# Two-layer gated cross-attention transformer with mixture-of-experts feed-forward blocks

A Trainium2 kernel in raw Bass, and a series of changes to it. Each change is traced through the code, then its result is given.

`flamingo` runs a chain of stages: a setup block, bias splitting, a first normalisation, attention and token blocks, then routing, expert matrix products and a weighted combine, with the second layer repeating the steps from attention on, using rotary attention. The residual `X`, the normalised rows `Y` and small constants such as `ident`, `identb`, `before` and `ones` stay in SBUF for the whole kernel, while many other buffers belong to one stage. Inside a stage each engine has its own program, and semaphores counted by `then_inc` and `wait_ge` order DMAs (16 per transfer) and compute instructions (1 each). Each stage takes its semaphores from `stage_semaphores`, which on exit clears and frees them and then runs `nc.all_engine_barrier()`. The setup block loads constants and gates, zeroes `xd0` and `xd1` in DRAM, and stores the key bias to `key_off`.

## The inputs

The reference program's inputs, by name, type and shape:

~~~text
x: float32 [8, 256, 256]
ctx_1024: float32 [8, 256, 256]
mask_1x1xSxS2_ik0: int32 [1, 1, 256, 256]
mask_1x1xSxS2_if1: int32 [1, 1, 256, 256]
mask_BxS2_bf1: bool [8, 256]
g_xattn: float32 [2]
g_ffn: float32 [2]
L0_xattn_m1_wq: float32 [256, 256]
L0_xattn_m1_bq: float32 [256]
L0_xattn_m1_wk: float32 [256, 256]
L0_xattn_m1_bk: float32 [256]
L0_xattn_m1_wv: float32 [256, 256]
L0_xattn_m1_bv: float32 [256]
L0_xattn_m1_wo: float32 [256, 256]
L0_xattn_m1_bo: float32 [256]
L0_xattn_ln1_g: float32 [256]
L0_xattn_ln1_b: float32 [256]
L0_xattn_m2_wq: float32 [256, 256]
L0_xattn_m2_bq: float32 [256]
L0_xattn_m2_wk: float32 [256, 256]
L0_xattn_m2_bk: float32 [256]
L0_xattn_m2_wv: float32 [256, 256]
L0_xattn_m2_bv: float32 [256]
L0_xattn_m2_wo: float32 [256, 256]
L0_xattn_m2_bo: float32 [256]
L0_xattn_ln2_g: float32 [256]
L0_xattn_ln2_b: float32 [256]
L0_xattn_ff_w1: float32 [256, 1024]
L0_xattn_ff_b1: float32 [1024]
L0_xattn_ff_w2: float32 [1024, 256]
L0_xattn_ff_b2: float32 [256]
L0_xattn_ln3_g: float32 [256]
L0_xattn_ln3_b: float32 [256]
L0_ffn_W1: float32 [8, 256, 1024]
L0_ffn_b1: float32 [8, 1024]
L0_ffn_W2: float32 [8, 1024, 256]
L0_ffn_b2: float32 [8, 256]
L0_ffn_Wg: float32 [256, 8]
L0_ffn_bg: float32 [8]
L1_xattn_Wq: float32 [256, 256]
L1_xattn_bq: float32 [256]
L1_xattn_Wkv: float32 [256, 512]
L1_xattn_bkv: float32 [512]
L1_xattn_Wo: float32 [256, 256]
L1_xattn_bo: float32 [256]
L1_ffn_router_W: float32 [256, 8]
L1_ffn_router_b: float32 [8]
L1_ffn_W1: float32 [8, 256, 1024]
L1_ffn_b1: float32 [8, 1024]
L1_ffn_W2: float32 [8, 1024, 256]
L1_ffn_b2: float32 [8, 256]
~~~

## The kernel

This version passes the check below. Parts that the changes do not touch are left out, as marked.

~~~python
import concourse.bass as bass
from concourse import mybir
from contextlib import ExitStack, contextmanager
F32 = mybir.dt.float32
BF16 = mybir.dt.bfloat16
I32 = mybir.dt.int32
U32 = mybir.dt.uint32
U8 = mybir.dt.uint8
ACT = mybir.ActivationFunctionType
ALU = mybir.AluOpType
AXX = mybir.AxisListType.X
P = 128
B, SEQ, D = 8, 256, 256
H = 16
DK = D // H
NU = SEQ // P
NC = D // P
T = B * SEQ
NT = T // P
FF = 1024
NF = FF // P
NE = 8
EPS = 1e-5
NEG = -1.0e9
OFF = -1.0e30
Q_PARTS = (0, 0, 1, 0, 1, 2)
K_PARTS = (0, 1, 0, 2, 1, 0)
ROWS = len(Q_PARTS) * DK
ROW_KEY = ROWS
ROW_MAX = ROWS + 1
ROWS_ALL = ROWS + 3
VW = DK + 1
QUADS = H // 4
@contextmanager
def stage_semaphores(nc, tag):
    taken = []
    def sem(n):
        taken.append(nc.alloc_semaphore(f"{tag}_{n}"))
        return taken[-1]
    yield sem
    nc.clear_and_free_semaphores(taken)
    nc.all_engine_barrier()
NORM_STEPS = 8
def norm_tiles(sb):
    return {"stats": sb("stats", [P, NU, 6]), "mv": sb("mv", [P, NU, 2]), "ve": sb("ve", [P, NU]), "std": sb("std", [P, NU]),
            "r0": sb("r0", [P, NU]), "r1": sb("r1", [P, NU]), "r2": sb("r2", [P, NU]), "r3": sb("r3", [P, NU]), "rstd": sb("rstd", [P, NU])}
def norm_rows(nc, dve, x, y, t, step, std_done, n, waited):
# ... lines 48 to 65 left out
    for u in range(NU):
        ins = nc.vector.tensor_scalar(y[:, u, :], x[:, u, :], t["mv"][:, u, 0:1], t["rstd"][:, u:u + 1],
                                      ALU.subtract, ALU.mult)
    return ins
def norm_root(nc, act, t, step, std_done, n):
    act.wait_ge(step, NORM_STEPS * n + 3)
    nc.scalar.activation(t["std"][:, :], t["ve"][:, :], ACT.Sqrt).then_inc(std_done, 1)
def sequence_rows(a, n):
    if len(a.shape) == 3 and a.shape[0] == B:
        return a[n].rearrange("(u p) d -> p u d", p=P)
    return a[:, bass.ds(n * NU, NU), :]
def first_norm(nc, x, X, Y):
    with ExitStack() as ctx:
        sb = lambda n, s, d=F32: ctx.enter_context(nc.sbuf_tensor(f"ln_{n}", s, d))
# ... lines 80 to 82 left out
        t = norm_tiles(sb)
        loaded, x_kept, stored = ([sem(f"{n}{p}") for p in range(2)] for n in ("loaded", "x_kept", "stored"))
        step, std_done, normed, waited, waited_sp = sem("step"), sem("std_done"), sem("normed"), sem("waited"), sem("waited_sp")
        block = ctx.enter_context(nc.Block())
        @block.sync
        def _(sp):
            def load(n, p):
                sp.dma_start(xb[:, p, :, :], sequence_rows(x, n)).then_inc(loaded[p], 16)
            load(0, 0)
            load(1, 1)
            with sp.Fori(0, B // 2 - 1) as j:
                for p in range(2):
                    n = 2 * j + p
                    sp.wait_ge(normed, n + 1)
                    sp.sem_inc(waited_sp, 1)
                    sp.dma_start(sequence_rows(Y, n), yb[:, p, :, :]).then_inc(stored[p], 16)
                    sp.dma_start(sequence_rows(X, n), xb[:, p, :, :]).then_inc(x_kept[p], 16)
                    sp.wait_ge(x_kept[p], 16 * (j + 1))
                    sp.sem_inc(waited_sp, 1)
                    load(n + 2, p)
            for p in range(2):
                n = B - 2 + p
                sp.wait_ge(normed, n + 1)
                sp.dma_start(sequence_rows(Y, n), yb[:, p, :, :]).then_inc(stored[p], 16)
                sp.dma_start(sequence_rows(X, n), xb[:, p, :, :]).then_inc(x_kept[p], 16)
            for p in range(2):
                sp.wait_ge(stored[p], 16 * (B // 2))
                sp.wait_ge(x_kept[p], 16 * (B // 2))
        @block.scalar
        def _(act):
            with act.Fori(0, B) as n:
                norm_root(nc, act, t, step, std_done, n)
        @block.vector
        def _(dve):
            def norm(n, p, k):
                dve.wait_ge(loaded[p], 16 * (k + 1))
                norm_rows(nc, dve, xb[:, p], yb[:, p], t, step, std_done, n, waited).then_inc(normed, 1)
            norm(0, 0, 0)
            norm(1, 1, 0)
            with dve.Fori(1, B // 2) as j:
                for p in range(2):
                    dve.wait_ge(stored[p], 16 * j)
                    norm(2 * j + p, p, j)
def mask_setup(nc, mask, ident, Bm, BmT, R, tag):
    with ExitStack() as ctx:
        sb = lambda n, s, d: ctx.enter_context(nc.sbuf_tensor(f"{tag}_{n}", s, d))
# ... lines 129 to 134 left out
        pT = [ctx.enter_context(nc.psum_tensor(f"{tag}_pT{k}", [P, 512], F32)) for k in range(2)]
        loaded, step, turned = sem("loaded"), sem("step"), sem("turned")
        block = ctx.enter_context(nc.Block())
        @block.sync
        def _(sp):
            sp.dma_start(mi[:, :, :], mask[0, 0].rearrange("(u p) k -> p u k", p=P)).then_inc(loaded, 16)
        @block.vector
        def _(dve):
            dve.wait_ge(loaded, 16)
            nc.vector.tensor_scalar(keep[:, :, :], mi[:, :, :], 0.0, None, ALU.not_equal).then_inc(step, 1)
            dve.wait_ge(step, 1)
            nc.vector.tensor_reduce(rowkeep[:, :], keep[:, :, :], AXX, ALU.max).then_inc(step, 1)
            dve.wait_ge(step, 2)
            nc.vector.tensor_scalar(bias[:, :, :], keep[:, :, :], 1.0, -NEG, ALU.subtract, ALU.mult).then_inc(step, 1)
            dve.wait_ge(step, 3)
            for u in range(NU):
                nc.vector.tensor_scalar(Bm[:, u * SEQ:(u + 1) * SEQ], bias[:, u, :], rowkeep[:, u:u + 1], None, ALU.mult)
                nc.vector.tensor_scalar(keep[:, u, :], bias[:, u, :], rowkeep[:, u:u + 1], None, ALU.mult)
                ins = nc.vector.tensor_scalar(rowtile[:, u, :], bias[:, u, 0:P], 0.0, rowkeep[:, u:u + 1], ALU.mult, ALU.add)
            ins.then_inc(step, 1)
            dve.wait_ge(turned, 1)
            nc.vector.tensor_copy(BmT[:, :], pT[0][:, :])
            nc.vector.tensor_copy(R[:, :], pT[1][:, 0:SEQ])
        @block.tensor
        def _(pe):
            pe.wait_ge(step, 4)
            for kt in range(NU):
                for u in range(NU):
                    nc.tensor.transpose(pT[0][:, kt * SEQ + u * P:kt * SEQ + (u + 1) * P],
                                        keep[:, u, kt * P:(kt + 1) * P], ident[:, :])
            for u in range(NU):
                ins = nc.tensor.transpose(pT[1][:, u * P:(u + 1) * P], rowtile[:, u, :], ident[:, :])
            ins.then_inc(turned, 1)
def attention(nc, tag, c, src, ctx_in, w, out_ao, mask=None, rope=None):
    cross = ctx_in is not None
    masked = mask is not None
    with ExitStack() as ctx:
        sb = lambda n, s, d=F32: ctx.enter_context(nc.sbuf_tensor(f"{tag}_{n}", s, d))
        sem = ctx.enter_context(stage_semaphores(nc, tag))
        pair = lambda n: [sem(n + "0"), sem(n + "1")]
        bank = lambda n: ctx.enter_context(nc.psum_tensor(f"{tag}_{n}", [P, 512], F32))
# ... lines 176 to 184 left out
        QS, KS = sb("QS", [P, 2, H, SEQ], BF16), sb("KS", [P, 2, H, SEQ], BF16)
        V = sb("V", [P, 2, NU, H * VW + 32])
        PT = sb("PT", [P, 4, NU * SEQ])
        OTS = sb("OTS", [P, 2, SEQ])
        AO = sb("AO", [P, 2, NU, D])
        rec = sb("rec", [P, NU, 4])
        mx = sb("mx", [P, NU, H])
        MQ = sb("MQ", [P, NU, 2 * H], BF16)
        MT = sb("MT", [2 * H, SEQ], BF16)
# ... lines 194 to 204 left out
        dram = lambda n, s: nc.dram_tensor(f"{tag}_{n}", s, BF16, kind="Internal").ap()
# ... lines 206 to 221 left out
        N_W = 6 + 4 * bool(rope) + 4 * bool(rope)
# ... lines 223 to 231 left out
        def _(sp):
# ... lines 233 to 236 left out
            def load_x(n, p, k):
                if not (isinstance(n, int) and n < 2):
                    wait(t_ready, n - 1)
                sp.dma_start(yb[:, p, :, :], sequence_rows(src, n)).then_inc(x_loaded[p], 16)
                if cross:
                    if not (isinstance(n, int) and n < 2):
                        wait(tc_ready, n - 1)
                    sp.dma_start(cin[:, p, :, :], sequence_rows(ctx_in, n)).then_inc(c_loaded[p], 16)
            def stack(n, p, k):
                if not (isinstance(n, int) and n < 2):
                    wait(pv_done, 16 * n - 12)
                elif isinstance(n, int) and n == 0:
                    wait(ready0, 1)
                for side, (parts, dram, dst, which) in enumerate(((pq, q_dram, QS, Q_PARTS), (pk, k_dram, KS, K_PARTS))):
                    wait(part3, 2 * n + 1 + side)
                    sp.dma_start(dram[p].rearrange("s (c r) t -> r s c t", r=P), parts[:, :, :, :]).then_inc(spread[side], 16)
                    wait(spread[side], 16 * (n + 1))
                    for r, part in enumerate(which):
                        sp.dma_start(dst[r * DK:(r + 1) * DK, p, :, :],
                                     dram[p, part].rearrange("(h d) t -> d h t", d=DK)).then_inc(stacked[p], 16)
                if rope:
# ... lines 258 to 292 left out
        def _(pe):
            ident = c["ident"]
            identb = c["identb"]
            def turn(n, p, k):
                pe.wait_ge(x_loaded[p], 16 * (k + 1))
# ... lines 298 to 300 left out
                for cc in range(NC):
                    for u in range(NU):
                        ins = nc.tensor.transpose(bankA[:, cc * SEQ + u * P:cc * SEQ + (u + 1) * P],
                                                  yb[:, p, u, cc * P:(cc + 1) * P], ident[:, :])
                ins.then_inc(t_ready, 1)
                if cross:
# ... lines 307 to 310 left out
                    for cc in range(NC):
                        for u in range(NU):
                            ins = nc.tensor.transpose(bankB[:, cc * SEQ + u * P:cc * SEQ + (u + 1) * P],
                                                      cin[:, p, u, cc * P:(cc + 1) * P], ident[:, :])
                    ins.then_inc(tc_ready, 1)
            def turn_max(n, more):
# ... lines 317 to 320 left out
                for u in range(NU):
                    ins = nc.tensor.transpose(bankB16[0:2 * H, u * P:(u + 1) * P], MQ[:, u, :], identb[:, :])
                ins.then_inc(mt_ready, 1)
            def product(dst, wt, rhs, done):
                for cc in range(NC):
                    for kc in range(NC):
                        ins = nc.tensor.matmul(dst[:, cc * SEQ:(cc + 1) * SEQ], wt[:, kc, cc * P:(cc + 1) * P],
                                               rhs[:, kc, :], start=(kc == 0), stop=(kc == NC - 1))
                ins.then_inc(done, 1)
            def project(n, p, k):
                pe.wait_ge(t_out, n + 1)
# ... lines 332 to 352 left out
            def scores(n, p, k, h):
# ... lines 354 to 357 left out
                if masked:
                    nc.tensor.matmul(bk_[:, :], identb[:, :], mask[0][:, :], start=True, stop=False)
                for u in range(NU):
                    ins = nc.tensor.matmul(bk_[:, u * SEQ:(u + 1) * SEQ], QS[0:rows, p, h, u * P:(u + 1) * P],
                                           KS[0:rows, p, h, :], start=not masked, stop=(not masked or u == NU - 1))
                ins.then_inc(s_ready, 1)
            def scores_T(n, p, k, h):
# ... lines 365 to 368 left out
                if masked:
                    nc.tensor.matmul(bk_[:, :], identb[:, :], mask[1][:, :], start=True, stop=False)
                for u in range(NU):
                    ins = nc.tensor.matmul(bk_[:, u * SEQ:(u + 1) * SEQ], KS[0:ROWS_ALL, p, h, u * P:(u + 1) * P],
# ... lines 373 to 385 left out
            def turn_out(n, g, more):
# ... lines 387 to 399 left out
                for u in range(NU):
                    ins = nc.tensor.transpose(bk_[:, u * P:(u + 1) * P], OTS[:, g % 2, u * P:(u + 1) * P], ident[:, :])
                ins.then_inc(ot_turned, 1)
            def first():
# ... lines 404 to 428 left out
        def _(act):
# ... lines 430 to 448 left out
            def keys(n):
                if rope:
                    return
                act.wait_ge(k_ready, n + 1)
                if not (isinstance(n, int) and n == 0):
# ... lines 454 to 492 left out
        def _(pool):
            def split(n):
                if rope:
                    for side, (f, t) in enumerate(((fq, tq), (fk, tk))):
                        pool.wait_ge((qr_out, kr_out)[side], n + 1)
                        nc.gpsimd.tensor_tensor(f[:, :], f[:, :], t[:, :], ALU.add).then_inc(f_sum, 1)
                for side, (f, r, parts) in enumerate(((fq, rq, pq), (fk, rk, pk))):
                    pool.wait_ge(part1, 2 * n + 1 + side)
                    nc.gpsimd.tensor_tensor(r[:, :], f[:, :], parts[:, 0, :, :].rearrange("p c t -> p (c t)"),
                                            ALU.subtract).then_inc(rest1, 1)
                for side, (r, parts) in enumerate(((rq, pq), (rk, pk))):
                    pool.wait_ge(part2, 2 * n + 1 + side)
                    nc.gpsimd.tensor_tensor(parts[:, 2, :, :].rearrange("p c t -> p (c t)"), r[:, :],
                                            parts[:, 1, :, :].rearrange("p c t -> p (c t)"), ALU.subtract).then_inc(part3, 1)
            def body(n, p, k, project_next, load):
                if project_next:
                    split(n + 1)
            steps(pool, body, lambda: split(0))
        @block.vector
        def _(dve):
            def queries(n):
# ... lines 514 to 521 left out
                if rope:
                    for src_, b_, tab, dst, rdy, out in ((bankB, bqs, sinq, tq, qr_ready, qr_out),
                                                         (bankA, bk, cosk, fk, k_ready, k_out),
                                                         (bankB, bks, sink, tk, kr_ready, kr_out)):
                        dve.wait_ge(rdy, n + 1)
                        if dst is fk and not (isinstance(n, int) and n == 0):
                            dve.wait_ge(rest1, 2 * n)
                        for cc in range(NC):
                            cols = slice(cc * SEQ, (cc + 1) * SEQ)
                            ins = nc.vector.scalar_tensor_tensor(dst[:, cols], src_[:, cols], b_[:, cc:cc + 1],
                                                                 tab[:, :], ALU.add, ALU.mult)
                        ins.then_inc(out, 1)
# ... lines 534 to 568 left out
            def normalise(n, p, k, g):
# ... lines 570 to 576 left out
                for u in range(NU):
                    dst = AO[:, p, u, g * 4 * DK:(g + 1) * 4 * DK].rearrange("p (h e) -> p h e", e=DK)
                    ins = nc.vector.tensor_tensor(dst, o[:, 4 * u:4 * u + 4, 0:DK],
                                                  rec[:, u, :].unsqueeze(2).broadcast_to([P, 4, DK]), ALU.mult)
                ins.then_inc(head_norm, 1)
# ... lines 582 to 619 left out
def token_block(nc, tag, c, X, Y, AO, w, affine, gate, ffn):
    with ExitStack() as ctx:
        sb = lambda n, s, d=F32: ctx.enter_context(nc.sbuf_tensor(f"{tag}_{n}", s, d))
        sem = ctx.enter_context(stage_semaphores(nc, tag))
        pair = lambda n: [sem(n + "0"), sem(n + "1")]
        bank = lambda n: ctx.enter_context(nc.psum_tensor(f"{tag}_{n}", [P, 512], F32))
        ident = c["ident"]
        ab = sb("ab", [P, 2, NU, D])
        yb = ab if ffn else (sb("yb", [P, 2, NU, D]) if affine else None)
# ... lines 629 to 701 left out
        def _(pe):
            def turn(n, p, k):
                pe.wait_ge(a_loaded[p], 16 * (k + 1))
                pe.wait_ge(t_out, n + 1)
                for cc in range(NC):
                    for u in range(NU):
                        ins = nc.tensor.transpose(bankT[p][:, cc * SEQ + u * P:cc * SEQ + (u + 1) * P],
                                                  ab[:, p, u, cc * P:(cc + 1) * P], ident[:, :])
                ins.then_inc(turned, 1)
            def project(n, p):
# ... lines 712 to 780 left out
        def _(pool):
            def first():
                pool.wait_ge(w_loaded, n_w)
            def body(n, p, k, more, more2):
                pool.wait_ge((a_loaded if ffn else y_loaded)[p], 16 * (k + 1))
                pool.wait_ge(z_done, n + 2)
                nc.gpsimd.tensor_tensor(yb_bias[:, :, :], yb[:, p, :, :], rows(bias), ALU.add).then_inc(ybb_done, 1)
                pool.wait_ge(normed1, n + 1)
                nc.gpsimd.tensor_tensor(zg[:, :, :], zn[:, :, :], rows(gain), ALU.mult).then_inc(gained, 1)
                pool.wait_ge(gained, n + 1)
                if gate is None:
                    pool.wait_ge(y_stored[p], 16 * (k + 1))
                    nc.gpsimd.tensor_tensor(ob[:, p, :, :], zg[:, :, :], rows(shift), ALU.add).then_inc(finished, 1)
                else:
                    pool.wait_ge(x_new, n + 1)
                    nc.gpsimd.tensor_tensor(wb[:, :, :], zg[:, :, :], rows(shift), ALU.add).then_inc(shifted, 1)
            if affine:
                by_sequence(pool, first, body)
        @block.vector
        def _(dve):
# ... lines 801 to 809 left out
            def body(n, p, k, more, more2):
# ... lines 811 to 821 left out
                if gate is None:
                    return
                dve.wait_ge(x_loaded[p], 16 * (k + 1))
                dve.wait_ge(x_stored[p], 16 * (k + 1))
# ... lines 826 to 835 left out
def router(nc, tag, c, Y, wg, bg, L):
    with ExitStack() as ctx:
        sb = lambda n, s, d=F32: ctx.enter_context(nc.sbuf_tensor(f"{tag}_{n}", s, d))
        sem = ctx.enter_context(stage_semaphores(nc, tag))
        pair = lambda n: [sem(n + "0"), sem(n + "1")]
        bank = lambda n: ctx.enter_context(nc.psum_tensor(f"{tag}_{n}", [P, 512], F32))
# ... lines 842 to 844 left out
        bankT, bankL = [bank("T0"), bank("T1")], [bank("L0"), bank("L1")]
        w_loaded, loaded, stored = sem("w_loaded"), pair("loaded"), pair("stored")
        turned, t_out, l_ready, l_out, waited = sem("turned"), sem("t_out"), sem("l_ready"), sem("l_out"), sem("waited")
        block = ctx.enter_context(nc.Block())
        @block.sync
        def _(sp):
            def wait(semaphore, value):
                sp.wait_ge(semaphore, value)
                if not isinstance(value, int):
                    sp.sem_inc(waited, 1)
            def load(n, p):
                sp.dma_start(yb[:, p, :, :], sequence_rows(Y, n)).then_inc(loaded[p], 16)
            def first():
                sp.dma_start(w[:, :, :], wg.rearrange("(c p) e -> p c e", p=P)).then_inc(w_loaded, 16)
                sp.dma_start(b[:, :], bg.partition_broadcast(P)).then_inc(w_loaded, 16)
                load(0, 0)
                load(1, 1)
            def body(n, p, k, more, more2):
                if more2:
                    wait(turned, n + 1)
                    load(n + 2, p)
                wait(l_out, n + 3)
                sp.dma_start(sequence_rows(L, n), lb[:, p, :, :]).then_inc(stored[p], 16)
            by_sequence(sp, first, body)
            for p in range(2):
                sp.wait_ge(stored[p], 16 + 16 * (B // 2))
        @block.tensor
        def _(pe):
            def turn(n, p, k):
                pe.wait_ge(loaded[p], 16 * (k + 1))
                pe.wait_ge(t_out, n + 1)
                for cc in range(NC):
                    for u in range(NU):
                        ins = nc.tensor.transpose(bankT[p][:, cc * SEQ + u * P:cc * SEQ + (u + 1) * P],
                                                  yb[:, p, u, cc * P:(cc + 1) * P], c["ident"][:, :])
                ins.then_inc(turned, 1)
            def body(n, p, k, more, more2):
# ... lines 882 to 895 left out
        def _(act):
            def body(n, p, k, more, more2):
                act.wait_ge(turned, n + 1)
                act.wait_ge(l_ready, n + 1)
                nc.scalar.activation(yT[:, p, :, :].rearrange("p c t -> p (c t)"), bankT[p][:, :], ACT.Copy).then_inc(t_out, 1)
            def first():
                act.sem_inc(t_out, 2)
                act.sem_inc(l_ready, 2)
            by_sequence(act, first, body)
        @block.vector
        def _(dve):
            def body(n, p, k, more, more2):
                dve.wait_ge(l_ready, n + 3)
                dve.wait_ge(stored[p], 16 * (k + 1))
                nc.vector.tensor_tensor(lb[:, p, :, :], bankL[p][:, 0:NU * NE].rearrange("p (u e) -> p u e", u=NU),
                                        b[:, :].unsqueeze(1).broadcast_to([P, NU, NE]), ALU.add).then_inc(l_out, 1)
            def first():
                dve.sem_inc(l_out, 2)
                for p in range(2):
                    dve.sem_inc(stored[p], 16)
                dve.wait_ge(w_loaded, 32)
            by_sequence(dve, first, body)
def bias_parts(nc, tag, b1, b2, parts):
    with ExitStack() as ctx:
        sb = lambda n, s, d=F32: ctx.enter_context(nc.sbuf_tensor(f"{tag}_{n}", s, d))
        bf, r1, r2, q = sb("bf", [NE, FF + D]), sb("r1", [NE, FF + D]), sb("r2", [NE, FF + D]), sb("q", [NE, 3, FF + D], BF16)
        sem = ctx.enter_context(stage_semaphores(nc, tag))
        loaded, step, stored = sem("loaded"), sem("step"), sem("stored")
        block = ctx.enter_context(nc.Block())
        @block.sync
        def _(sp):
            sp.dma_start(bf[:, 0:FF], b1).then_inc(loaded, 16)
            sp.dma_start(bf[:, FF:FF + D], b2).then_inc(loaded, 16)
            sp.wait_ge(step, 5)
            sp.dma_start(parts.rearrange("s e n -> e s n"), q[:, :, :]).then_inc(stored, 16)
            sp.wait_ge(stored, 16)
        @block.vector
        def _(dve):
            dve.wait_ge(loaded, 32)
            nc.vector.tensor_copy(q[:, 0, :], bf[:, :]).then_inc(step, 1)
            dve.wait_ge(step, 1)
            nc.vector.tensor_tensor(r1[:, :], bf[:, :], q[:, 0, :], ALU.subtract).then_inc(step, 1)
            dve.wait_ge(step, 2)
            nc.vector.tensor_copy(q[:, 1, :], r1[:, :]).then_inc(step, 1)
            dve.wait_ge(step, 3)
            nc.vector.tensor_tensor(r2[:, :], r1[:, :], q[:, 1, :], ALU.subtract).then_inc(step, 1)
            dve.wait_ge(step, 4)
            nc.vector.tensor_copy(q[:, 2, :], r2[:, :]).then_inc(step, 1)
def route(nc, tag, c, L, Y, top, slots, xd, dest, weight, slot_expert, gate):
    with ExitStack() as ctx:
        sb = lambda n, s, d=F32: ctx.enter_context(nc.sbuf_tensor(f"{tag}_{n}", s, d))
# ... lines 947 to 961 left out
        rank = ctx.enter_context(nc.psum_tensor(f"{tag}_rank", [P, 512], F32))
        count = ctx.enter_context(nc.psum_tensor(f"{tag}_count", [P, 512], F32))
# ... lines 964 to 1027 left out
        def _(act):
            act.wait_ge(step, marks["centred"])
            nc.scalar.activation(expd[:, :, :], eq[:, :, :], ACT.Exp).then_inc(exp_done, 1)
        @block.tensor
        def _(pe):
            pe.wait_ge(step, marks["chosen"])
            nc.tensor.matmul(rank[:, 0:NT * NE], c["before"][:, :], chosen[:, :], start=True, stop=False)
            for j in range(1, NT):
                nc.tensor.matmul(rank[:, 0:NT * NE], c["ones"][:, :], padded[:, (NT - j) * NE:(2 * NT - j) * NE],
                                 start=False, stop=(j == NT - 1))
            for j in range(NT):
                ins = nc.tensor.matmul(count[:, 0:NE], c["ones"][:, :], chosen[:, j * NE:(j + 1) * NE],
                                       start=(j == 0), stop=(j == NT - 1))
            ins.then_inc(ranked, 1)
        @block.gpsimd
        def _(pool):
            pool.iota(slot_no[:, :], pattern=[[1, slots]], base=0, channel_multiplier=0,
                      allow_small_or_imprecise_dtypes=True).then_inc(iota_done, 1)
            pool.wait_ge(step, marks["dest"])
            for t in range(NT):
                for i in range(top):
                    pool.indirect_dma_start(out=xd, out_offset=bass.IndirectOffsetOnAxis(ap=dest[i][:, t:t + 1], axis=0),
                                            in_=Y[:, t, :], in_offset=None).then_inc(scattered, 16)
            pool.wait_ge(scattered, 16 * NT * top)
def experts(nc, tag, c, slots, xd, yd, slot_expert, w1_in, w2_in, parts):
    with ExitStack() as ctx:
        sb = lambda n, s, d=F32: ctx.enter_context(nc.sbuf_tensor(f"{tag}_{n}", s, d))
        sem = ctx.enter_context(stage_semaphores(nc, tag))
        pair = lambda n: [sem(n + "0"), sem(n + "1")]
        bank = lambda n, w=512: ctx.enter_context(nc.psum_tensor(f"{tag}_{n}", [P, w], F32))
# ... lines 1058 to 1067 left out
        block = ctx.enter_context(nc.Block())
        ident = c["ident"]
        odd = slots % 2
        assert odd
# ... lines 1072 to 1107 left out
        def _(pool):
            pool.dma_start(bp[:, :], parts.rearrange("s e n -> s (e n)")).then_inc(b_loaded, 16)
            for e in range(NE):
                pool.dma_start(W1[:, e, :, :], w1_in[e].rearrange("(c p) n -> p c n", p=P)).then_inc(e_loaded[e], 16)
                pool.dma_start(W2[:, e, :, :], w2_in[e].rearrange("(c p) n -> p c n", p=P)).then_inc(e_loaded[e], 16)
            for e in range(NE):
                pool.wait_ge(e_loaded[e], 32)
                pool.sem_inc(w_ready, 1)
        @block.tensor
        def _(pe):
            def turn_x(s, p, k):
                pe.wait_ge(x_loaded[p], 16 * (k + 1))
                pe.wait_ge(x_out, s + 1)
                for cc in range(NC):
                    ins = nc.tensor.transpose(bankX[:, cc * P:(cc + 1) * P], xs[:, p, cc * P:(cc + 1) * P], ident[:, :])
                ins.then_inc(x_turned, 1)
            def expert_of(s):
                return nc.tensor.value_load(slot_expert[0:1, bass.ds(s, 1)], min_val=0, max_val=NE - 1)
            def up(s, p, e):
                pe.wait_ge(w_ready, e + 1)
# ... lines 1128 to 1130 left out
                for half in range(2):
                    cols = slice(half * 512, (half + 1) * 512)
                    nc.tensor.matmul(bankH[:, cols], c["ones"][0:3, :], bp[:, bass.ds(e * (FF + D) + half * 512, 512)],
                                     start=True, stop=False)
                    for cc in range(NC):
# ... lines 1136 to 1138 left out
            def turn_h(s):
                pe.wait_ge(h_out, s + 2)
                pe.wait_ge(ht_out, s + 1)
                for f in range(NF):
                    ins = nc.tensor.transpose(bankHT[:, f * P:(f + 1) * P], hs[:, f * P:(f + 1) * P], ident[:, :])
                ins.then_inc(h_turned, 1)
            def down(s, e):
                pe.wait_ge(ht_out, s + 2)
                pe.wait_ge(y_out, s + 1)
                w2e = W2[:, bass.ds(e, 1), :, :].rearrange("p o c n -> p (o c) n")
                nc.tensor.matmul(bankY[:, 0:D], c["ones"][0:3, :], bp[:, bass.ds(e * (FF + D) + FF, D)], start=True, stop=False)
                for f in range(NF):
                    ins = nc.tensor.matmul(bankY[:, 0:D], hT[:, f * P:(f + 1) * P], w2e[:, f, :],
# ... lines 1152 to 1167 left out
        def _(act):
            def bring_x(s, p):
                act.wait_ge(x_turned, s + 1)
                if not (isinstance(s, int) and s < 2):
                    act.wait_ge(h_ready, s - 1)
                nc.scalar.activation(xT[:, p, :], bankX[:, 0:D], ACT.Copy).then_inc(x_out, 1)
            def bring_h(s):
                act.wait_ge(h_turned, s + 2)
                act.wait_ge(y_ready, s + 1)
                nc.scalar.activation(hT[:, :], bankHT[:, :], ACT.Copy).then_inc(ht_out, 1)
            def first():
                act.sem_inc(x_out, 1)
                act.sem_inc(ht_out, 1)
                act.sem_inc(y_ready, 1)
                bring_x(0, 0)
                bring_x(1, 1)
                bring_h(0)
            def body(s, p, k, more):
                if more:
                    bring_x(s + 1, 1 - p)
                bring_h(s)
            by_slot(act, first, body, lambda: None)
        @block.vector
        def _(dve):
            def relu(s):
                dve.wait_ge(h_ready, s + 1)
                dve.wait_ge(h_turned, s + 1)
                nc.vector.tensor_scalar(hs[:, :], bankH[:, :], 0.0, None, ALU.max).then_inc(h_out, 1)
            def out_rows(s, p, k):
                dve.wait_ge(y_ready, s + 2)
                dve.wait_ge(y_stored[p], 16 * (k + 1))
                nc.vector.tensor_copy(ys[:, p, :], bankY[:, 0:D]).then_inc(y_out, 1)
            def first():
                dve.sem_inc(h_out, 1)
                dve.sem_inc(h_turned, 1)
                dve.sem_inc(y_out, 1)
                for p in range(2):
                    dve.sem_inc(y_stored[p], 16)
                relu(0)
            def body(s, p, k, more):
                relu(s)
                out_rows(s - 1, 1 - p, k - 1 + p)
            by_slot(dve, first, body, lambda: out_rows(slots - 1, 0, (slots - 1) // 2))
def combine(nc, tag, X, Y, top, yd, dest, weight, out=None):
    with ExitStack() as ctx:
        sb = lambda n, s, d=F32: ctx.enter_context(nc.sbuf_tensor(f"{tag}_{n}", s, d))
        sem = ctx.enter_context(stage_semaphores(nc, tag))
        RING = 8
        g = sb("g", [P, RING, D])
        t = norm_tiles(sb)
        gathered = [sem(f"gathered{r}") for r in range(RING)]
        added, step, root, waited, stored, normed = sem("added"), sem("step"), sem("root"), sem("waited"), sem("stored"), sem("normed")
        block = ctx.enter_context(nc.Block())
        @block.gpsimd
        def _(pool):
            for q in range(NT * top):
                i, t_ = q // NU % top, q // (NU * top) * NU + q % NU
                if q >= RING:
                    pool.wait_ge(added, q - RING + 1)
                pool.indirect_dma_start(out=g[:, q % RING, :], out_offset=None, in_=yd,
                                        in_offset=bass.IndirectOffsetOnAxis(ap=dest[i][:, t_:t_ + 1], axis=0)
                                        ).then_inc(gathered[q % RING], 16)
        @block.vector
        def _(dve):
            for n in range(B):
                for i in range(top):
                    for u in range(NU):
                        tt = n * NU + u
                        q = (n * top + i) * NU + u
                        dve.wait_ge(gathered[q % RING], 16 * (q // RING + 1))
                        if i:
                            dve.wait_ge(added, q - NU + 1)
                        nc.vector.scalar_tensor_tensor(X[:, tt, :], g[:, q % RING, :], weight[i][:, tt:tt + 1], X[:, tt, :],
                                                       ALU.mult, ALU.add).then_inc(added, 1)
                if out is None:
                    dve.wait_ge(added, (n + 1) * NU * top)
                    norm_rows(nc, dve, X[:, n * NU:(n + 1) * NU, :], Y[:, n * NU:(n + 1) * NU, :], t, step, root, n, waited).then_inc(normed, 1)
                    dve.wait_ge(normed, n + 1)
        @block.scalar
        def _(act):
            if out is None:
                for n in range(B):
                    norm_root(nc, act, t, step, root, n)
        @block.sync
        def _(sp):
            if out is not None:
                for n in range(B):
                    sp.wait_ge(added, (n + 1) * NU * top)
                    sp.dma_start(sequence_rows(out, n), X[:, n * NU:(n + 1) * NU, :]).then_inc(stored, 16)
                sp.wait_ge(stored, 16 * B)
SLOTS0 = (2 * T + (P - 1) * NE) // P
SLOTS1 = (T + (P - 1) * NE) // P
def flamingo(nc, a, out):
    dram = lambda n, s, d=F32: nc.dram_tensor(n, s, d, kind="Internal").ap()
    xd0, yd0 = dram("xd0", (SLOTS0 * P, D)), dram("yd0", (SLOTS0 * P, D))
    xd1, yd1 = dram("xd1", (SLOTS1 * P, D)), dram("yd1", (SLOTS1 * P, D))
    parts0, parts1 = dram("parts0", (3, NE, FF + D), BF16), dram("parts1", (3, NE, FF + D), BF16)
    key_off = dram("key_off", (B, SEQ), BF16)
    ctx_in = a["ctx_1024"]
    with ExitStack() as ctx:
        sb = lambda n, s, d=F32: ctx.enter_context(nc.sbuf_tensor(n, s, d))
        ident, identb = sb("ident", [P, P]), sb("identb", [P, P], BF16)
        before, ones = sb("before", [P, P], BF16), sb("ones", [P, P], BF16)
        gates = sb("gates", [P, 4])
        L = sb("L", [P, NT, NE])
        dest = [sb(f"dest{i}", [P, NT], U32) for i in range(2)]
        weight = [sb(f"weight{i}", [P, NT]) for i in range(2)]
        slot_expert = sb("slot_expert", [1, SLOTS0], I32)
        X, Y = sb("X", [P, NT, D]), sb("Y", [P, NT, D])
        c = {"ident": ident, "identb": identb, "before": before, "ones": ones}
        gate_x0, gate_x1, gate_f0, gate_f1 = (gates[:, i:i + 1] for i in range(4))
        with ExitStack() as s:
            sbs = lambda n, sh, d=F32: s.enter_context(nc.sbuf_tensor(n, sh, d))
            raw, zero = sbs("raw", [P, 4]), sbs("zero", [P, D])
            keys_u, off = sbs("keys_u", [B, SEQ], U8), sbs("off", [B, SEQ], BF16)
            sem = s.enter_context(stage_semaphores(nc, "setup"))
            loaded, done, zeroed, made = sem("loaded"), sem("done"), sem("zeroed"), sem("made")
            block = s.enter_context(nc.Block())
            @block.sync
            def _(sp):
                for dst, src in ((ident, "c_ident"), (identb, "c_identb"), (before, "c_before"), (ones, "c_ones")):
                    sp.dma_start(dst[:, :], a[src]).then_inc(done, 16)
                sp.dma_start(raw[:, 0:2], a["g_xattn"].partition_broadcast(P)).then_inc(loaded, 16)
                sp.dma_start(raw[:, 2:4], a["g_ffn"].partition_broadcast(P)).then_inc(loaded, 16)
                sp.dma_start(keys_u[:, :], a["mask_BxS2_bf1"]).then_inc(loaded, 16)
                sp.wait_ge(zeroed, 1)
                for xd, slots in ((xd0, SLOTS0), (xd1, SLOTS1)):
                    sp.dma_start(xd.rearrange("(s p) d -> p s d", p=P),
                                 zero[:, :].unsqueeze(1).broadcast_to([P, slots, D])).then_inc(done, 16)
                sp.wait_ge(made, 2)
                sp.dma_start(key_off, off[:, :]).then_inc(done, 16)
                sp.wait_ge(done, 16 * 7)
            @block.vector
            def _(dve):
                nc.vector.memset(zero[:, :], 0.0).then_inc(zeroed, 1)
                dve.wait_ge(loaded, 48)
                nc.vector.tensor_scalar(off[:, :], keys_u[:, :], 1.0, -OFF, ALU.subtract, ALU.mult).then_inc(made, 1)
            @block.scalar
            def _(act):
                act.wait_ge(loaded, 48)
                nc.scalar.activation(gates[:, :], raw[:, :], ACT.Tanh).then_inc(made, 1)
        bias_parts(nc, "bp0", a["L0_ffn_b1"], a["L0_ffn_b2"], parts0)
        bias_parts(nc, "bp1", a["L1_ffn_b1"], a["L1_ffn_b2"], parts1)
        first_norm(nc, a["x"], X, Y)
        def xattn_weights(pre):
            return {k: a[pre + k] for k in ("wq", "bq", "wk", "bk", "wv", "bv")}
        with nc.sbuf_tensor("AO0", [P, NT, D], F32) as AO:
            for i, mask in ((1, "mask_1x1xSxS2_ik0"), (2, "mask_1x1xSxS2_if1")):
                pre = f"L0_xattn_m{i}_"
                with nc.sbuf_tensor(f"Bm{i}", [P, NU * SEQ], BF16) as Bm, nc.sbuf_tensor(f"BmT{i}", [P, NU * SEQ], BF16) as BmT, \
                        nc.sbuf_tensor(f"R{i}", [P, SEQ], F32) as R:
                    mask_setup(nc, a[mask], ident, Bm, BmT, R, f"mask{i}")
                    attention(nc, f"att{i}", c, Y, ctx_in if i == 2 else None, xattn_weights(pre), AO, mask=(Bm, BmT, R))
                token_block(nc, f"mid{i}", c, X, Y, AO, {"wo": a[pre + "wo"], "b": a[pre + "bo"], "g": a[f"L0_xattn_ln{i}_g"],
                                                          "beta": a[f"L0_xattn_ln{i}_b"]}, affine=True, gate=None, ffn=False)
        token_block(nc, "ffn", c, X, Y, None, {"w1": a["L0_xattn_ff_w1"], "b1": a["L0_xattn_ff_b1"], "w2": a["L0_xattn_ff_w2"],
                                               "b": a["L0_xattn_ff_b2"], "g": a["L0_xattn_ln3_g"], "beta": a["L0_xattn_ln3_b"]},
                    affine=True, gate=gate_x0, ffn=True)
        router(nc, "router0", c, Y, a["L0_ffn_Wg"], a["L0_ffn_bg"], L)
        route(nc, "route0", c, L, Y, 2, SLOTS0, xd0, dest, weight, slot_expert, gate_f0)
        experts(nc, "exp0", c, SLOTS0, xd0, yd0, slot_expert, a["L0_ffn_W1"], a["L0_ffn_W2"], parts0)
        combine(nc, "comb0", X, Y, 2, yd0, dest, weight)
        with nc.sbuf_tensor("AO1", [P, NT, D], F32) as AO:
            wkv, bkv = a["L1_xattn_Wkv"], a["L1_xattn_bkv"]
            w = {"wq": a["L1_xattn_Wq"], "bq": a["L1_xattn_bq"], "wk": wkv[:, 0:D], "bk": bkv[0:D], "wv": wkv[:, D:2 * D],
                 "bv": bkv[D:2 * D], "wqs": a["c_wq_pairs"], "bqs": a["c_bq_pairs"], "wks": a["c_wk_pairs"], "bks": a["c_bk_pairs"]}
            attention(nc, "att3", c, Y, ctx_in, w, AO, rope={"keys": a["mask_BxS2_bf1"], "key_off": key_off, **{
                k: a["c_" + k] for k in ("cosq", "sinq", "cosk", "sink")}})
            token_block(nc, "out", c, X, Y, AO, {"wo": a["L1_xattn_Wo"], "b": a["L1_xattn_bo"]}, affine=False, gate=gate_x1, ffn=False)
        router(nc, "router1", c, Y, a["L1_ffn_router_W"], a["L1_ffn_router_b"], L)
        route(nc, "route1", c, L, Y, 1, SLOTS1, xd1, dest, weight, slot_expert, gate_f1)
        experts(nc, "exp1", c, SLOTS1, xd1, yd1, slot_expert, a["L1_ffn_W1"], a["L1_ffn_W2"], parts1)
        combine(nc, "comb1", X, Y, 1, yd1, dest, weight, out=out)
def constants():
    import numpy as np
    import ml_dtypes
    bf16 = ml_dtypes.bfloat16
    f = np.float32
    inv = (f(1.0) / f(10000.0) ** (np.arange(0, DK, 2, dtype=f) / f(DK))).astype(f)
    pos = (f(10.0) * (np.arange(SEQ, dtype=f) / f(SEQ))).astype(f)
    angle = (pos[:, None] * inv).astype(f)
    pair = (np.arange(P) % DK) // 2
    cos, sin = np.cos(angle).T[pair].astype(f), np.sin(angle).T[pair].astype(f)
    sign = np.where(np.arange(P) % 2 == 0, f(-1), f(1))[:, None]
    return {"c_ident": np.eye(P, dtype=f), "c_identb": np.eye(P, dtype=f).astype(bf16),
            "c_before": np.triu(np.ones((P, P), f), 1).astype(bf16), "c_ones": np.ones((P, P), bf16),
            "c_cosk": cos, "c_sink": sin * sign, "c_cosq": cos * f(0.125), "c_sinq": sin * sign * f(0.125)}
def kernel(**inputs):
    import numpy as np
    import concourse.bacc as bacc
    from concourse.bass_utils import run_bass_kernel_spmd
    def pairs(w):
        return w.reshape(w.shape[:-1] + (-1, 2))[..., ::-1].reshape(w.shape)
    given = {k: np.asarray(v) for k, v in inputs.items()}
    given["mask_BxS2_bf1"] = given["mask_BxS2_bf1"].view(np.uint8)
    given["c_wq_pairs"], given["c_bq_pairs"] = pairs(given["L1_xattn_Wq"]), pairs(given["L1_xattn_bq"])
    given["c_wk_pairs"] = pairs(np.ascontiguousarray(given["L1_xattn_Wkv"][:, :D]))
    given["c_bk_pairs"] = pairs(given["L1_xattn_bkv"][:D])
    given.update(constants())
    nc = bacc.Bacc("TRN2", target_bir_lowering=False, num_devices=1)
    arrays, aps = {}, {}
    for name, v in given.items():
        v = np.ascontiguousarray(v)
        arrays[f"in_{name}"] = v
        aps[name] = nc.dram_tensor(f"in_{name}", v.shape, mybir.dt.from_np(v.dtype), kind="ExternalInput").ap()
    out = nc.dram_tensor("out_0", (B, SEQ, D), F32, kind="ExternalOutput").ap()
    flamingo(nc, aps, out)
    return run_bass_kernel_spmd(nc, [arrays], core_ids=[0]).results[0]["out_0"]
~~~

## The check

Each version is built for the chip and then run in the instruction-level simulator with its race detector on. The run must end, and the outputs must be finite and agree with the reference within bounds. A version can fail by a data race (a PSUM bank conflict among them), a semaphore race, a deadlock, NaN or inf, wrong values, a read of memory that it has not written, or a refusal by the build. The simulator fills memory that was never written with NaN and refuses most reads of bytes that still belong to an earlier tile.

## Change 1, to the kernel above

~~~diff
--- before.py
+++ after.py
@@ -1278,15 +1278,15 @@
         gate_x0, gate_x1, gate_f0, gate_f1 = (gates[:, i:i + 1] for i in range(4))
         with ExitStack() as s:
             sbs = lambda n, sh, d=F32: s.enter_context(nc.sbuf_tensor(n, sh, d))
-            raw, zero = sbs("raw", [P, 4]), sbs("zero", [P, D])
+            raw, zero, before_f = sbs("raw", [P, 4]), sbs("zero", [P, D]), sbs("before_f", [P, P])
             keys_u, off = sbs("keys_u", [B, SEQ], U8), sbs("off", [B, SEQ], BF16)
             sem = s.enter_context(stage_semaphores(nc, "setup"))
             loaded, done, zeroed, made = sem("loaded"), sem("done"), sem("zeroed"), sem("made")
             block = s.enter_context(nc.Block())
             @block.sync
             def _(sp):
-                for dst, src in ((ident, "c_ident"), (identb, "c_identb"), (before, "c_before"), (ones, "c_ones")):
-                    sp.dma_start(dst[:, :], a[src]).then_inc(done, 16)
+                sp.dma_start(ident[:, :], a["c_ident"]).then_inc(loaded, 16)
+                sp.dma_start(before_f[:, :], a["c_before"]).then_inc(loaded, 16)
                 sp.dma_start(raw[:, 0:2], a["g_xattn"].partition_broadcast(P)).then_inc(loaded, 16)
                 sp.dma_start(raw[:, 2:4], a["g_ffn"].partition_broadcast(P)).then_inc(loaded, 16)
                 sp.dma_start(keys_u[:, :], a["mask_BxS2_bf1"]).then_inc(loaded, 16)
@@ -1296,11 +1296,14 @@
                                  zero[:, :].unsqueeze(1).broadcast_to([P, slots, D])).then_inc(done, 16)
                 sp.wait_ge(made, 2)
                 sp.dma_start(key_off, off[:, :]).then_inc(done, 16)
-                sp.wait_ge(done, 16 * 7)
+                sp.wait_ge(done, 16 * 3)
             @block.vector
             def _(dve):
                 nc.vector.memset(zero[:, :], 0.0).then_inc(zeroed, 1)
-                dve.wait_ge(loaded, 48)
+                dve.wait_ge(loaded, 16 * 5)
+                nc.vector.tensor_copy(identb[:, :], ident[:, :])
+                nc.vector.tensor_copy(before[:, :], before_f[:, :])
+                nc.vector.memset(ones[:, :], 1.0)
                 nc.vector.tensor_scalar(off[:, :], keys_u[:, :], 1.0, -OFF, ALU.subtract, ALU.mult).then_inc(made, 1)
             @block.scalar
             def _(act):
@@ -1340,8 +1343,6 @@
         combine(nc, "comb1", X, Y, 1, yd1, dest, weight, out=out)
 def constants():
     import numpy as np
-    import ml_dtypes
-    bf16 = ml_dtypes.bfloat16
     f = np.float32
     inv = (f(1.0) / f(10000.0) ** (np.arange(0, DK, 2, dtype=f) / f(DK))).astype(f)
     pos = (f(10.0) * (np.arange(SEQ, dtype=f) / f(SEQ))).astype(f)
@@ -1349,8 +1350,7 @@
     pair = (np.arange(P) % DK) // 2
     cos, sin = np.cos(angle).T[pair].astype(f), np.sin(angle).T[pair].astype(f)
     sign = np.where(np.arange(P) % 2 == 0, f(-1), f(1))[:, None]
-    return {"c_ident": np.eye(P, dtype=f), "c_identb": np.eye(P, dtype=f).astype(bf16),
-            "c_before": np.triu(np.ones((P, P), f), 1).astype(bf16), "c_ones": np.ones((P, P), bf16),
+    return {"c_ident": np.eye(P, dtype=f), "c_before": np.triu(np.ones((P, P), f), 1),
             "c_cosk": cos, "c_sink": sin * sign, "c_cosq": cos * f(0.125), "c_sinq": sin * sign * f(0.125)}
 def kernel(**inputs):
     import numpy as np
~~~

This change loads `ident` and a new float32 `before_f` under `loaded`, builds `identb`, `before` and `ones` on the vector engine, and lowers the final `done` wait to `16 * 3`. Two things are to be checked: whether the vector writes of `identb`, `before` and `ones` finish before later stages read them, and whether `act.wait_ge(loaded, 48)` passes only after both loads of `raw` have landed.

On the vector queue the copies into `identb` and `before` and `nc.vector.memset(ones[:, :], 1.0)` stand ahead of the `tensor_scalar` that increments `made`. Their wait, `dve.wait_ge(loaded, 16 * 5)`, equals the sum of all five DMAs on `loaded`. The queue is strict FIFO and `nc.all_engine_barrier()` closes the stage, so later stages find the three buffers written.

The five DMAs on `loaded` fill, in issue order, `ident`, `before_f`, `raw[:, 0:2]`, `raw[:, 2:4]` and `keys_u`, 5 x 16 = 80 in all. The scalar engine has `act.wait_ge(loaded, 48)`, the sum of only three. The Trainium skill ("DMA: Bandwidth & Descriptors") states that when DMAs in flight share a semaphore, early completions of a later one can fill the count for an earlier one.

So 48 names no particular three transfers. Even taken in issue order, the first three reach 48 with `raw[:, 2:4]` still in flight. The `ACT.Tanh` instruction reads all four columns of `raw`, so it can compute `gates` from bytes that have not arrived.

Verdict: it fails with a semaphore race.

Result: the version failed with a semaphore race.

~~~text
SemaphoreRace: Activation (I-74) waits for semaphore $100 setup_loaded >= 48, which can be met by SP (I-52) (incremented it to 16), SP (I-53) (incremented it to 32), SP (I-54) (incremented it to 48) and also by SP (I-54) (incremented it to 48), SP (I-55) (incremented it to 64), SP (I-56) (incremented it to 80): on hardware the wait may pass after either.
~~~

## Change 2, to the kernel above

~~~diff
--- before.py
+++ after.py
@@ -1278,15 +1278,15 @@
         gate_x0, gate_x1, gate_f0, gate_f1 = (gates[:, i:i + 1] for i in range(4))
         with ExitStack() as s:
             sbs = lambda n, sh, d=F32: s.enter_context(nc.sbuf_tensor(n, sh, d))
-            raw, zero = sbs("raw", [P, 4]), sbs("zero", [P, D])
+            raw, zero, before_f = sbs("raw", [P, 4]), sbs("zero", [P, D]), sbs("before_f", [P, P])
             keys_u, off = sbs("keys_u", [B, SEQ], U8), sbs("off", [B, SEQ], BF16)
             sem = s.enter_context(stage_semaphores(nc, "setup"))
             loaded, done, zeroed, made = sem("loaded"), sem("done"), sem("zeroed"), sem("made")
             block = s.enter_context(nc.Block())
             @block.sync
             def _(sp):
-                for dst, src in ((ident, "c_ident"), (identb, "c_identb"), (before, "c_before"), (ones, "c_ones")):
-                    sp.dma_start(dst[:, :], a[src]).then_inc(done, 16)
+                sp.dma_start(ident[:, :], a["c_ident"]).then_inc(loaded, 16)
+                sp.dma_start(before_f[:, :], a["c_before"]).then_inc(loaded, 16)
                 sp.dma_start(raw[:, 0:2], a["g_xattn"].partition_broadcast(P)).then_inc(loaded, 16)
                 sp.dma_start(raw[:, 2:4], a["g_ffn"].partition_broadcast(P)).then_inc(loaded, 16)
                 sp.dma_start(keys_u[:, :], a["mask_BxS2_bf1"]).then_inc(loaded, 16)
@@ -1296,15 +1296,18 @@
                                  zero[:, :].unsqueeze(1).broadcast_to([P, slots, D])).then_inc(done, 16)
                 sp.wait_ge(made, 2)
                 sp.dma_start(key_off, off[:, :]).then_inc(done, 16)
-                sp.wait_ge(done, 16 * 7)
+                sp.wait_ge(done, 16 * 3)
             @block.vector
             def _(dve):
                 nc.vector.memset(zero[:, :], 0.0).then_inc(zeroed, 1)
-                dve.wait_ge(loaded, 48)
+                dve.wait_ge(loaded, 16 * 5)
+                nc.vector.tensor_copy(identb[:, :], ident[:, :])
+                nc.vector.tensor_copy(before[:, :], before_f[:, :])
+                nc.vector.memset(ones[:, :], 1.0)
                 nc.vector.tensor_scalar(off[:, :], keys_u[:, :], 1.0, -OFF, ALU.subtract, ALU.mult).then_inc(made, 1)
             @block.scalar
             def _(act):
-                act.wait_ge(loaded, 48)
+                act.wait_ge(loaded, 16 * 5)
                 nc.scalar.activation(gates[:, :], raw[:, :], ACT.Tanh).then_inc(made, 1)
         bias_parts(nc, "bp0", a["L0_ffn_b1"], a["L0_ffn_b2"], parts0)
         bias_parts(nc, "bp1", a["L1_ffn_b1"], a["L1_ffn_b2"], parts1)
@@ -1340,8 +1343,6 @@
         combine(nc, "comb1", X, Y, 1, yd1, dest, weight, out=out)
 def constants():
     import numpy as np
-    import ml_dtypes
-    bf16 = ml_dtypes.bfloat16
     f = np.float32
     inv = (f(1.0) / f(10000.0) ** (np.arange(0, DK, 2, dtype=f) / f(DK))).astype(f)
     pos = (f(10.0) * (np.arange(SEQ, dtype=f) / f(SEQ))).astype(f)
@@ -1349,8 +1350,7 @@
     pair = (np.arange(P) % DK) // 2
     cos, sin = np.cos(angle).T[pair].astype(f), np.sin(angle).T[pair].astype(f)
     sign = np.where(np.arange(P) % 2 == 0, f(-1), f(1))[:, None]
-    return {"c_ident": np.eye(P, dtype=f), "c_identb": np.eye(P, dtype=f).astype(bf16),
-            "c_before": np.triu(np.ones((P, P), f), 1).astype(bf16), "c_ones": np.ones((P, P), bf16),
+    return {"c_ident": np.eye(P, dtype=f), "c_before": np.triu(np.ones((P, P), f), 1),
             "c_cosk": cos, "c_sink": sin * sign, "c_cosq": cos * f(0.125), "c_sinq": sin * sign * f(0.125)}
 def kernel(**inputs):
     import numpy as np
~~~

This change builds `identb`, `before` and `ones` on the vector engine from `ident`, a new `before_f` and a memset, and makes both `loaded` waits `16 * 5`. Two things are to be checked: whether the three vector writes, which carry no increment, complete before any later stage reads their buffers, and whether `done` at `16 * 3` covers every DMA that still increments it.

After `dve.wait_ge(loaded, 16 * 5)` the vector queue holds the copy into `identb`, the copy into `before`, `nc.vector.memset(ones[:, :], 1.0)`, and last the `tensor_scalar` with `.then_inc(made, 1)`. The 80 awaited is the sum of all five DMAs on `loaded`, so `ident` and `before_f` are complete when copied. The Trainium skill ("PSUM — Partial Sum Buffer") states that the VectorE queue is strict FIFO and that an increment attached to an engine instruction fires on its completion. `sp.wait_ge(made, 2)` needs that increment, and `nc.all_engine_barrier()` follows before any later stage. The copied values are 0 and 1, exact in BF16.

`done` is now incremented by three DMAs: the fills of `xd0` and `xd1` and the store to `key_off`, 3 x 16 = 48. `sp.wait_ge(done, 16 * 3)` asks for that full sum, so all three have landed and no increment is outstanding when `nc.clear_and_free_semaphores(taken)` runs. The scalar engine's wait of 80 likewise covers both loads of `raw`.

Verdict: it passes the check.

Result: the version passed the check.

## Change 3, to the kernel above

~~~diff
--- before.py
+++ after.py
@@ -1296,7 +1296,7 @@
                                  zero[:, :].unsqueeze(1).broadcast_to([P, slots, D])).then_inc(done, 16)
                 sp.wait_ge(made, 2)
                 sp.dma_start(key_off, off[:, :]).then_inc(done, 16)
-                sp.wait_ge(done, 16 * 7)
+                sp.wait_ge(done, 16 * 3)
             @block.vector
             def _(dve):
                 nc.vector.memset(zero[:, :], 0.0).then_inc(zeroed, 1)
~~~

This change lowers the sync engine's last wait in the setup block from `16 * 7` to `16 * 3` on `done` and leaves the DMAs that increment it as they were. Two things are to be checked: whether `done` at `16 * 3` implies that the store to `key_off` and the fills of `xd0` and `xd1` have landed, and whether no increment of `done` is outstanding when `stage_semaphores` clears it.

Seven DMAs increment `done` by 16 each: four constant loads, the fills of `xd0` and `xd1`, and the store to `key_off`, 112 in all. The last wait is `sp.wait_ge(done, 16 * 3)`, which asks for 48. The four constant loads alone bring 64, so the wait can pass with neither fill nor the store landed. `sp.wait_ge(made, 2)` delays the issue of the store until `off` exists; it counts no DMA on `done`.

The wait on `done` is the sync engine's last instruction in the block. The exit of `stage_semaphores` then runs `nc.clear_and_free_semaphores(taken)`, and nothing else orders the clear after the three late DMAs. Constants land, the store is issued, the wait passes, `done` is cleared, and then up to 3 x 16 = 48 increments arrive on a semaphore already freed.

A second fault has the same root: `zero` and `off` leave their scope while those DMAs may still read them. The clear is met first, because it stands ahead of the barrier and of every later stage that could reuse those bytes.

Verdict: it fails with a semaphore race.

Result: the version failed with a semaphore race.

~~~text
SemaphoreRace: Pool (I-89) clears semaphore 101:setup_done from 112 to 0 but is not ordered after these increments of it, which may then land after it:
  SP (I-60) (incremented it to 80)
  SP (I-61) (incremented it to 96)
  SP (I-63) (incremented it to 112)
~~~

## Change 4, on top of change 2

~~~diff
--- before.py
+++ after.py
@@ -1300,10 +1300,7 @@
             @block.vector
             def _(dve):
                 nc.vector.memset(zero[:, :], 0.0).then_inc(zeroed, 1)
-                dve.wait_ge(loaded, 16 * 5)
-                nc.vector.tensor_copy(identb[:, :], ident[:, :])
-                nc.vector.tensor_copy(before[:, :], before_f[:, :])
-                nc.vector.memset(ones[:, :], 1.0)
+                dve.wait_ge(loaded, 48)
                 nc.vector.tensor_scalar(off[:, :], keys_u[:, :], 1.0, -OFF, ALU.subtract, ALU.mult).then_inc(made, 1)
             @block.scalar
             def _(act):
~~~

This change removes the vector instructions that fill `identb`, `before` and `ones` and lowers the vector engine's wait on `loaded` from `16 * 5` to 48. Two things are to be checked: whether `loaded` at 48 implies that `keys_u` has landed before `off` is computed, and whether `identb`, `before` and `ones` are each written before `attention`, `route` and `experts` read them.

In the version it starts from, five DMAs increment `loaded`: `ident`, `before_f`, `raw[:, 0:2]`, `raw[:, 2:4]` and `keys_u`, 80 in all. The vector engine now has `dve.wait_ge(loaded, 48)`, and the next instruction reads `keys_u`, whose load is issued fifth. In issue order 48 is reached by the third load. The Trainium skill ("DMA: Bandwidth & Descriptors") adds that nothing orders DMAs across the 16 engines, so 48 stands for no fixed set of transfers. The scalar engine's `16 * 5` holds back the store to `key_off` through `made`, but not the computation of `off`, which can already have used bytes of `keys_u` that had not arrived.

`identb`, `before` and `ones` now have no writer: their DMAs were gone already and the vector instructions are removed here. `identb[:, :]` in `attention`, `c["before"][:, :]` in `route` and `c["ones"][0:3, :]` in `experts` would read unwritten memory. That second fault is reached later, because setup is the first stage and its wait on `loaded` precedes every one of these reads.

Verdict: it fails with a semaphore race.

Result: the version failed with a semaphore race.

~~~text
SemaphoreRace: DVE (I-67) waits for semaphore $100 setup_loaded >= 48, which can be met by SP (I-52) (incremented it to 16), SP (I-53) (incremented it to 32), SP (I-54) (incremented it to 48) and also by SP (I-54) (incremented it to 48), SP (I-55) (incremented it to 64), SP (I-56) (incremented it to 80): on hardware the wait may pass after either.
~~~
